# A change to a kernel

A Trainium2 kernel in raw Bass. Each change is traced through the code before it is run; then its result is given, and at the end why.

## The inputs

From the reference program:

~~~python
kernel_name = 'mk_adj_preln_d1_adj_r2_8334d9'
_drawn_inputs = setup_inputs
def setup_inputs(seed: int=0):
    np.random.seed(seed)
    _w = jnp.asarray
    def _rec_inputs():
        import jax
        import jax.numpy as jnp
        _gk = jax.random.key(seed)
        x = -0.0005207 + 1.001 * jax.random.normal(jax.random.fold_in(_gk, 1), (16, 512, 128), jnp.float32)
        _a = jax.random.bernoulli(jax.random.fold_in(_gk, 2), 0.0078125, (16, 512, 512))
        _a = jnp.logical_or(_a, jnp.swapaxes(_a, -1, -2))
        _a = jnp.logical_or(_a, jnp.eye(512, dtype=bool))
        adj = _a.astype(jnp.int32)
        return (x, adj)
    x, adj = _rec_inputs()
    def _L0_gnn_setup():
        import jax, jax.numpy as jnp
        import numpy as np
        BS, N, D, R = (16, 256, 128, 2)
        key = jax.random.key(seed)
        ks = jax.random.split(key, 9)
        s = 1.0 / np.sqrt(D)
        return {'encoded_spans': jax.random.normal(ks[0], (BS, N, D), dtype=jnp.float32), 'w_rel1': jax.random.normal(ks[1], (R, D, D), dtype=jnp.float32) * s, 'w_root1': jax.random.normal(ks[2], (D, D), dtype=jnp.float32) * s, 'b1': jnp.zeros((D,), dtype=jnp.float32), 'w_rel2': jax.random.normal(ks[3], (R, D, D), dtype=jnp.float32) * s, 'w_root2': jax.random.normal(ks[4], (D, D), dtype=jnp.float32) * s, 'b2': jnp.zeros((D,), dtype=jnp.float32), 'aug_adj': jax.random.randint(ks[5], (BS, N, N), 0, 16, dtype=jnp.int64), 'punct_graph': jax.random.randint(ks[6], (BS, N, N), 0, 16, dtype=jnp.int64)}
    _L0_gnn_all = _L0_gnn_setup()
    _L0_gnn_in = {k: v for k, v in _L0_gnn_all.items() if k in ('w_rel1', 'w_root1', 'b1', 'w_rel2', 'w_root2', 'b2')}
    del _L0_gnn_all
    return {'x': x, 'adj': adj, 'L0_gnn_w_rel1': _L0_gnn_in['w_rel1'], 'L0_gnn_w_root1': _L0_gnn_in['w_root1'], 'L0_gnn_b1': _L0_gnn_in['b1'], 'L0_gnn_w_rel2': _L0_gnn_in['w_rel2'], 'L0_gnn_w_root2': _L0_gnn_in['w_root2'], 'L0_gnn_b2': _L0_gnn_in['b2']}
def setup_inputs(seed=0):
    import zlib
    import numpy as np
    out = dict(_drawn_inputs(seed))
    spreads = {'L0_gnn_b1': (0.0, 0.1), 'L0_gnn_b2': (0.0, 0.1)}
    factors = {}
    for name, (base, spread) in spreads.items():
        noise = np.random.default_rng([zlib.crc32(name.encode()), seed]).standard_normal(out[name].shape)
        drawn = base * np.exp(spread * noise) if base else spread * noise
        out[name] = jnp.asarray(drawn.astype(out[name].dtype))
    for name, factor in factors.items():
        out[name] = (out[name] * factor).astype(out[name].dtype)
    return out
~~~

## The kernel

This version passes the check below. Parts that the changes do not touch are left out, as marked.

~~~python
from contextlib import ExitStack
import concourse.bass as bass
from concourse import mybir
F32 = mybir.dt.float32
F32R = mybir.dt.float32r
BF16 = mybir.dt.bfloat16
I32 = mybir.dt.int32
ALU = mybir.AluOpType
ACT = mybir.ActivationFunctionType
P = 128
EPS = 1e-5
def graph_block_kernel(nc, x, adj, w_rel1, w_root1, b1, w_rel2, w_root2, b2, out):
    BATCHES, N, D = x.shape
    K = N // P
    assert D == P and N == K * P and K % 2 == 0
    ADJ, MASKS, TWO = 3, 5, 2
    PROMPT = 2
    WEIGHT_LOADS = 3
    EMPTY_REL, REL, ROOT = 0, 1, 2
    adj_rows = adj.rearrange("b (k p) j -> b p k j", p=P)
    x_rows = x.rearrange("b (k p) d -> b p k d", p=P)
    out_rows = out.rearrange("b (k p) d -> b p k d", p=P)
    rdeg_all = nc.dram_tensor("rdeg_all", [BATCHES, N], F32).ap()
    LAST = BATCHES - 1
    def has(b):
        return 0 <= b < BATCHES
    def columns(half):
        return slice(0, N) if half is None else slice(half * N // 2, (half + 1) * N // 2)
    def blocks(half):
        return slice(0, K) if half is None else slice(half * K // 2, (half + 1) * K // 2)
    def upto(b, half):
        return b + 1 if half is None else b + 1 + half
    with ExitStack() as ctx:
        def sb(name, shape, dt):
            return ctx.enter_context(nc.sbuf_tensor(name, shape, dt))
        def sbs(name, count, shape, dt):
            return [sb(f"{name}{i}", shape, dt) for i in range(count)]
        def psum(name, shape, dt):
            return ctx.enter_context(nc.psum_tensor(name, shape, dt))
        def sem(name):
            return ctx.enter_context(nc.semaphore(name))
        x_all = sb("x_all", [P, BATCHES * K, D], F32)
        adj_in = sbs("adj_in", ADJ, [P, K, N], I32)
        mask = sbs("mask", MASKS, [P, K, N], F32R)
        weights = sb("weights", [P, 2, 3, D], F32)
        weights_hi = sb("weights_hi", [P, 2, 2, D], F32R)
# ... lines 47 to 52 left out
        ones = sb("ones", [P, 1], BF16)
        ident = sb("ident", [P, P], F32)
        minus_half = sb("minus_half", [P, K], F32)
        minus_one = sb("minus_one", [P, K], F32)
        eps = sb("eps", [P, K], F32)
        block_stats = sbs("block_stats", TWO, [P, K, 6], F32)
        mean_var = sbs("mean_var", TWO, [P, K, 2], F32)
        var_eps = sbs("var_eps", TWO, [P, K], F32)
        neg_mean = sbs("neg_mean", TWO, [P, K], F32)
        rstd = sbs("rstd", TWO, [P, K], F32)
        shift = sbs("shift", TWO, [P, K], F32)
        h0 = sbs("h0", TWO, [P, K, D], F32)
        h0_hi = sbs("h0_hi", TWO, [P, K, D], F32R)
        h0_lo = sbs("h0_lo", TWO, [P, K, D], F32R)
        h0T_hi = sbs("h0T_hi", TWO, [P, N], F32R)
        h0T_lo = sbs("h0T_lo", TWO, [P, N], F32R)
        minus_h1_hi = sbs("minus_h1_hi", TWO, [P, K, D], F32R)
        minus_h1_lo = sbs("minus_h1_lo", TWO, [P, K, D], F32R)
        minus_h1T = sbs("minus_h1T", TWO, [P, N], F32)
        minus_h1T_hi = sbs("minus_h1T_hi", TWO, [P, N], F32R)
        minus_h1T_lo = sbs("minus_h1T_lo", TWO, [P, N], F32R)
        minus_h2T = sbs("minus_h2T", TWO, [P, N], F32)
        expT = [sb(f"expT_l{i}", [P, N], F32) for i in range(2)]
        nT = [sbs(f"nT_l{i}_", TWO, [P, N], F32) for i in range(2)]
        nT_hi = [sbs(f"nT_hi_l{i}_", TWO, [P, N], F32R) for i in range(2)]
        nT_lo = [sbs(f"nT_lo_l{i}_", TWO, [P, N], F32R) for i in range(2)]
        deg = sbs("deg", TWO, [P, K], F32)
        rdeg = sbs("rdeg", PROMPT, [P, K], F32)
        rdegT = sbs("rdegT", TWO, [K, P], F32)
        rdeg_row = sbs("rdeg_row", MASKS, [P, N], F32)
        out_sb = sbs("out_sb", TWO, [P, K, D], F32)
        agg_ps = [psum(f"agg_ps_l{i}", [P, N], F32) for i in range(2)]
        v_ps = [psum(f"v_ps_l{i}", [P, N], F32) for i in range(2)]
        h0T_ps = psum("h0T_ps", [P, N], F32)
        minus_h1_ps = psum("minus_h1_ps", [P, K, D], F32)
        minus_h2_ps = psum("minus_h2_ps", [P, K, D], F32)
        deg_ps = psum("deg_ps", [P, N], F32)
        x_loaded = [sem(f"x_loaded{i}") for i in range(BATCHES)]
        adj_loaded = [[sem(f"adj_loaded{i}_{half}") for half in range(2)] for i in range(ADJ)]
        out_stored = [sem(f"out_stored{i}") for i in range(TWO)]
        weights_loaded = [sem(f"weights_loaded_l{i}") for i in range(2)]
        constants_set = sem("constants_set")
        ident_zeroed = sem("ident_zeroed")
        var_eps_done = sem("var_eps_done")
        neg_mean_done = sem("neg_mean_done")
# ... lines 98 to 110 left out
        n_done = [sem(f"n_done_l{i}") for i in range(2)]
        n_hi_done = [sem(f"n_hi_done_l{i}") for i in range(2)]
        n_lo_done = [sem(f"n_lo_done_l{i}") for i in range(2)]
        exp_done = [sem(f"exp_done_l{i}") for i in range(2)]
        clipped_done = [sem(f"clipped_done_l{i}") for i in range(2)]
        h_done = [sem(f"h_done_l{i}") for i in range(2)]
        agg_done = [sem(f"agg_done_l{i}") for i in range(2)]
        linear_done = [sem(f"linear_done_l{i}") for i in range(2)]
        weights_hi_done = sem("weights_hi_done")
        weights_lo_done = sem("weights_lo_done")
        empty_relation_done = sem("empty_relation_done")
        bias_done = sem("bias_done")
        mask_done = sem("mask_done")
        block_stats_done = sem("block_stats_done")
        stats_done = sem("stats_done")
        deg_summed = sem("deg_summed")
        deg_done = sem("deg_done")
        deg_transposed = sem("deg_transposed")
        rdeg_done = sem("rdeg_done")
        rdeg_spread = sem("rdeg_spread")
        rdeg_row_done = sem("rdeg_row_done")
        rdeg_saved = [sem(f"rdeg_saved{i}") for i in range(TWO)]
        rdeg_row_loaded = [sem(f"rdeg_row_loaded{i}") for i in range(MASKS)]
        minus_bias_done = sem("minus_bias_done")
        h0_transposed = sem("h0_transposed")
        h1_transposed = sem("h1_transposed")
        h2_transposed = sem("h2_transposed")
        out_done = sem("out_done")
        def wait(eng, semaphore, count):
            if count > 0:
                eng.wait_ge(semaphore, count)
        def x_block(b, k):
            return x_all[:, b * K + k, :]
        def transfers(b, buffers):
            return len(range(b, PROMPT - 1, -buffers))
        block = ctx.enter_context(nc.Block())
        @block.sync
        def _(sp):
            def load_x(b):
                sp.dma_start(x_all[:, b * K:(b + 1) * K, :], x_rows[b]).then_inc(x_loaded[b], 16)
            def load_adj(b, half):
                wait(sp, mask_done, 2 * (b - ADJ + 1))
                sp.dma_start(adj_in[b % ADJ][:, blocks(half), :], adj_rows[b][:, blocks(half), :]
                             ).then_inc(adj_loaded[b % ADJ][half], 16)
            def load_weights(layer):
                rel, root, b = ((w_rel1, w_root1, b1), (w_rel2, w_root2, b2))[layer]
                sp.dma_start(weights[:, layer, EMPTY_REL:REL + 1, :], rel.rearrange("r d e -> d r e")
                             ).then_inc(weights_loaded[layer], 16)
                sp.dma_start(weights[:, layer, ROOT, :], root).then_inc(weights_loaded[layer], 16)
                sp.dma_start(bias_in[:, layer:layer + 1], b.rearrange("(p a) -> p a", a=1)
                             ).then_inc(weights_loaded[layer], 16)
            def store(b, half=None):
                sp.wait_ge(out_done, upto(b, half))
                sp.dma_start(out_rows[b][:, blocks(half), :], out_sb[b % TWO][:, blocks(half), :]
                             ).then_inc(out_stored[b % TWO], 16)
            def save_rdeg(b):
                sp.wait_ge(rdeg_done, b + 1)
                sp.dma_start(rdeg_all[b].rearrange("(c q) -> c q", q=P), rdegT[b % TWO][:]
                             ).then_inc(rdeg_saved[b % TWO], 16)
            def spread_rdeg(b):
                sp.wait_ge(rdeg_saved[b % TWO], 16 * transfers(b, TWO))
                wait(sp, n_done[1], b - MASKS + 1)
                sp.dma_start(rdeg_row[b % MASKS][:], rdeg_all[b:b + 1, :].to_broadcast([P, N])
                             ).then_inc(rdeg_row_loaded[b % MASKS], 16)
            def step(s):
                load_adj(s, 1)
                save_rdeg(s - 1)
                load_adj(s + 2, 0)
                load_x(s + 3)
                spread_rdeg(s - 1)
                store(s - 6)
            load_x(0)
            load_adj(0, 0)
            load_adj(0, 1)
# ... lines 185 to 254 left out
            for i in range(TWO):
                sp.wait_ge(out_stored[i], 16 * (BATCHES // TWO + (i == LAST % TWO)))
        @block.tensor
        def _(pe):
            def multiply_empty_relation(layer):
                pe.wait_ge(weights_loaded[layer], 16 * WEIGHT_LOADS)
                pe.wait_ge(constants_set, 1)
                wait(pe, bias_done, layer)
                nc.tensor.matmul(v_ps[1][:, layer:layer + 1], weights[:, layer, EMPTY_REL, :], zeros[:],
                                 start=True, stop=True).then_inc(empty_relation_done, 1)
            def raise_clock():
                pe.wait_ge(constants_set, 1)
                for i in range(28):
                    nc.tensor.transpose(deg_ps[:, i % K * P:(i % K + 1) * P], ident[:], ident[:])
            def aggregate_first_hi(half):
                if half == 0:
                    pe.wait_ge(h0_hi_half_done, 1)
                    pe.wait_ge(mask_done, 1)
                else:
                    pe.wait_ge(h0_hi_done, 1)
                    pe.wait_ge(mask_done, 2)
                for k in range(half * K // 2, (half + 1) * K // 2):
                    nc.tensor.matmul(agg_ps[0][:], h0_hi[0][:, k, :], mask[0][:, k, :], start=(k == 0), stop=False)
            def aggregate_hi(layer, b, h_hi, h_hi_done, half=None):
                bank = agg_ps[0] if half == 1 else agg_ps[layer]
                if half == 1:
                    pe.wait_ge(n_done[0], b + 1)
                else:
                    wait(pe, n_done[layer], b)
                pe.wait_ge(h_hi_done, b + 1)
                pe.wait_ge(mask_done, 2 * (b + 1))
                c = columns(half)
                for k in range(K):
                    nc.tensor.matmul(bank[:, c], h_hi[b % TWO][:, k, :], mask[b % MASKS][:, k, c],
                                     start=(k == 0), stop=False)
            def aggregate_lo(layer, b, h_lo, h_lo_done, half=None):
                bank = agg_ps[0] if half == 1 else agg_ps[layer]
                pe.wait_ge(h_lo_done, b + 1)
                c = columns(half)
                for k in range(K):
                    mm = nc.tensor.matmul(bank[:, c], h_lo[b % TWO][:, k, :], mask[b % MASKS][:, k, c],
                                          start=False, stop=(k == K - 1))
                mm.then_inc(agg_done[layer], 1)
            def root_hi(layer, b, hT_hi, hT_hi_done, half=None):
                if b == 0:
                    pe.wait_ge(weights_lo_done, layer + 1)
                    if layer == 1:
                        pe.wait_ge(bias_done, 2)
                bank = v_ps[0] if half == 1 else v_ps[layer]
                if half == 1:
                    pe.wait_ge(h_done[0], b + 1)
                else:
                    wait(pe, h_done[layer], b)
                pe.wait_ge(hT_hi_done, b + 1)
                c = columns(half)
                for w in (weights_hi, weights_lo):
                    nc.tensor.matmul(bank[:, c], w[:, layer, ROOT - REL, :], hT_hi[b % TWO][:, c],
                                     start=(w is weights_hi), stop=False)
            def root_lo(layer, b, hT_lo, hT_lo_done, half=None):
                bank = v_ps[0] if half == 1 else v_ps[layer]
                pe.wait_ge(hT_lo_done, b + 1)
                c = columns(half)
                nc.tensor.matmul(bank[:, c], weights_hi[:, layer, ROOT - REL, :], hT_lo[b % TWO][:, c],
                                 start=False, stop=False)
            def rel_hi(layer, b, half=None):
                bank = v_ps[0] if half == 1 else v_ps[layer]
                pe.wait_ge(n_hi_done[layer], upto(b, half))
                c = columns(half)
                for w in (weights_hi, weights_lo):
                    nc.tensor.matmul(bank[:, c], w[:, layer, 0, :], nT_hi[layer][b % TWO][:, c],
                                     start=False, stop=False)
            def rel_lo(layer, b, half=None):
                bank = v_ps[0] if half == 1 else v_ps[layer]
                pe.wait_ge(n_lo_done[layer], upto(b, half))
                c = columns(half)
                nc.tensor.matmul(bank[:, c], weights_hi[:, layer, 0, :], nT_lo[layer][b % TWO][:, c],
                                 start=False, stop=True).then_inc(linear_done[layer], 1)
            def sum_degrees(b):
                pe.wait_ge(mask_done, 2 * (b + 1))
                pe.wait_ge(constants_set, 1)
                wait(pe, rdeg_done, b)
                wait(pe, rdeg_row_done, min(b, PROMPT))
                halves = mask[b % MASKS][:].bitcast(BF16).rearrange("p k (j t) -> p k j t", t=2)
                for c in range(K):
                    for k in range(K):
                        mm = nc.tensor.matmul(deg_ps[:, c:c + 1], halves[:, k, c * P:(c + 1) * P, 1], ones[:],
                                              start=(k == 0), stop=(k == K - 1))
                mm.then_inc(deg_summed, 1)
            def transpose_degree(b):
                pe.wait_ge(deg_done, b + 1)
                nc.tensor.transpose(deg_ps[0:K, P:2 * P], deg[b % TWO][:], ident[:]).then_inc(deg_transposed, 1)
            def spread_first_rdeg(b):
                pe.wait_ge(rdeg_done, b + 1)
                for c in range(K):
                    mm = nc.tensor.transpose(deg_ps[:, c * P:(c + 1) * P],
                                             rdeg[b][:, c:c + 1].to_broadcast([P, P]), ident[:])
                mm.then_inc(rdeg_spread, 1)
            def transpose_h0(b):
                pe.wait_ge(constants_set, 1)
                pe.wait_ge(h0_done, b + 1)
                wait(pe, h0T_lo_done, b)
                for k in range(K):
                    mm = nc.tensor.transpose(h0T_ps[:, k * P:(k + 1) * P], h0[b % TWO][:, k, :], ident[:])
                mm.then_inc(h0_transposed, 1)
            def transpose_h1(b):
                pe.wait_ge(h_done[0], b + 1)
                wait(pe, h1_lo_done, b)
                for k in range(K):
                    mm = nc.tensor.transpose(minus_h1_ps[:, k, :], minus_h1T[b % TWO][:, k * P:(k + 1) * P], ident[:])
                mm.then_inc(h1_transposed, 1)
            def transpose_h2(b, half=None):
                bank = minus_h1_ps if half == 1 else minus_h2_ps
                pe.wait_ge(h_done[1], upto(b, half))
                if half == 1:
                    pe.wait_ge(h1_lo_done, b + 1)
                else:
                    wait(pe, out_done, b)
                for k in range(K)[blocks(half)]:
                    mm = nc.tensor.transpose(bank[:, k, :], minus_h2T[b % TWO][:, k * P:(k + 1) * P], ident[:])
                mm.then_inc(h2_transposed, 1)
            def step(s):
                sum_degrees(s)
                transpose_h0(s)
                aggregate_lo(0, s - 1, h0_lo, h0_lo_done)
                root_hi(1, s - 3, minus_h1T_hi, h1T_hi_done)
                transpose_degree(s)
                transpose_h2(s - 4)
                transpose_h1(s - 2)
                root_lo(1, s - 3, minus_h1T_lo, h1T_lo_done)
                root_hi(0, s - 1, h0T_hi, h0T_hi_done)
                rel_hi(1, s - 3)
                aggregate_hi(1, s - 2, minus_h1_hi, h1_hi_done)
                rel_lo(1, s - 3)
                rel_hi(0, s - 1)
                root_lo(0, s - 1, h0T_lo, h0T_lo_done)
                aggregate_lo(1, s - 2, minus_h1_lo, h1_lo_done)
                rel_lo(0, s - 1)
                aggregate_hi(0, s, h0_hi, h0_hi_done)
            raise_clock()
            sum_degrees(0)
            transpose_h0(0)
            aggregate_first_hi(0)
            spread_first_rdeg(0)
            aggregate_first_hi(1)
            multiply_empty_relation(0)
            aggregate_lo(0, 0, h0_lo, h0_lo_done)
            sum_degrees(1)
            root_hi(0, 0, h0T_hi, h0T_hi_done)
            transpose_h0(1)
            spread_first_rdeg(1)
            root_lo(0, 0, h0T_lo, h0T_lo_done)
            aggregate_hi(0, 1, h0_hi, h0_hi_done)
            multiply_empty_relation(1)
            sum_degrees(2)
            rel_hi(0, 0)
            aggregate_lo(0, 1, h0_lo, h0_lo_done)
            transpose_degree(2)
            rel_lo(0, 0)
            transpose_h0(2)
            aggregate_hi(0, 2, h0_hi, h0_hi_done)
            aggregate_lo(0, 2, h0_lo, h0_lo_done)
            root_hi(0, 1, h0T_hi, h0T_hi_done)
            transpose_h1(0)
            root_lo(0, 1, h0T_lo, h0T_lo_done)
            rel_hi(0, 1)
            aggregate_hi(1, 0, minus_h1_hi, h1_hi_done)
            rel_lo(0, 1)
            aggregate_lo(1, 0, minus_h1_lo, h1_lo_done)
            root_hi(1, 0, minus_h1T_hi, h1T_hi_done)
            sum_degrees(3)
            transpose_h0(3)
            transpose_degree(3)
            root_lo(1, 0, minus_h1T_lo, h1T_lo_done)
            rel_hi(1, 0)
            transpose_h1(1)
            root_hi(0, 2, h0T_hi, h0T_hi_done)
            rel_lo(1, 0)
            root_lo(0, 2, h0T_lo, h0T_lo_done)
            aggregate_hi(1, 1, minus_h1_hi, h1_hi_done)
            rel_hi(0, 2)
            aggregate_lo(1, 1, minus_h1_lo, h1_lo_done)
            rel_lo(0, 2)
            aggregate_hi(0, 3, h0_hi, h0_hi_done)
            for s in range(4, 14):
                step(s)
            sum_degrees(14)
            aggregate_lo(0, 13, h0_lo, h0_lo_done)
            root_hi(1, 11, minus_h1T_hi, h1T_hi_done)
            transpose_h2(10)
            transpose_degree(14)
            transpose_h1(12)
            transpose_h0(14)
            root_lo(1, 11, minus_h1T_lo, h1T_lo_done)
            root_hi(0, 13, h0T_hi, h0T_hi_done)
            rel_hi(1, 11)
            aggregate_hi(1, 12, minus_h1_hi, h1_hi_done)
            rel_lo(1, 11)
            rel_hi(0, 13)
            root_lo(0, 13, h0T_lo, h0T_lo_done)
            aggregate_lo(1, 12, minus_h1_lo, h1_lo_done)
            rel_lo(0, 13)
            sum_degrees(15)
            aggregate_hi(0, 14, h0_hi, h0_hi_done)
            root_hi(1, 12, minus_h1T_hi, h1T_hi_done)
            aggregate_lo(0, 14, h0_lo, h0_lo_done)
            transpose_degree(15)
            transpose_h0(15)
            transpose_h2(11)
            root_lo(1, 12, minus_h1T_lo, h1T_lo_done)
            rel_hi(1, 12)
            root_hi(0, 14, h0T_hi, h0T_hi_done)
            transpose_h1(13)
            rel_lo(1, 12)
            root_lo(0, 14, h0T_lo, h0T_lo_done)
            rel_hi(0, 14)
            aggregate_hi(1, 13, minus_h1_hi, h1_hi_done)
            rel_lo(0, 14)
            aggregate_lo(1, 13, minus_h1_lo, h1_lo_done)
            transpose_h2(12)
            aggregate_hi(0, 15, h0_hi, h0_hi_done)
            root_hi(1, 13, minus_h1T_hi, h1T_hi_done)
            aggregate_lo(0, 15, h0_lo, h0_lo_done)
            root_hi(0, 15, h0T_hi, h0T_hi_done)
# ... lines 478 to 508 left out
        def _(act):
            def round_h1(b):
                act.wait_ge(h1_transposed, b + 1)
                wait(act, agg_done[1], b - 1)
                nc.scalar.activation(minus_h1_hi[b % TWO][:], minus_h1_ps[:], ACT.Copy).then_inc(h1_hi_done, 1)
            def copy_first_rdeg(b):
                act.wait_ge(rdeg_spread, b + 1)
                nc.scalar.activation(rdeg_row[b][:], deg_ps[:], ACT.Copy).then_inc(rdeg_row_done, 1)
            def normalise_first(half):
                act.wait_ge(rstd_done, 1)
                for k in range(half * K // 2, (half + 1) * K // 2):
                    a = nc.scalar.activation(h0[0][:, k, :], x_block(0, k), ACT.Relu,
                                             bias=shift[0][:, k:k + 1], scale=rstd[0][:, k:k + 1])
                a.then_inc((h0_half_done, h0_done)[half], 1)
            def round_first_h0(half):
                act.wait_ge((h0_half_done, h0_done)[half], 1)
                nc.scalar.activation(h0_hi[0][:, blocks(half), :], h0[0][:, blocks(half), :], ACT.Copy
                                     ).then_inc((h0_hi_half_done, h0_hi_done)[half], 1)
            def normalise(b):
                act.wait_ge(rstd_done, b + 1)
                wait(act, h0_transposed, b - 1)
                wait(act, h0_lo_done, b - 1)
                for k in range(K):
                    a = nc.scalar.activation(h0[b % TWO][:, k, :], x_block(b, k), ACT.Relu,
                                             bias=shift[b % TWO][:, k:k + 1], scale=rstd[b % TWO][:, k:k + 1])
                a.then_inc(h0_done, 1)
            def round_h0(b):
                act.wait_ge(h0_done, b + 1)
                wait(act, agg_done[0], b - 1)
                nc.scalar.activation(h0_hi[b % TWO][:], h0[b % TWO][:], ACT.Copy).then_inc(h0_hi_done, 1)
            def round_h0T(b):
                act.wait_ge(h0_transposed, b + 1)
                wait(act, linear_done[0], b - 1)
                nc.scalar.activation(h0T_hi[b % TWO][:], h0T_ps[:], ACT.Copy).then_inc(h0T_hi_done, 1)
            def round_h1T(b):
                act.wait_ge(h_done[0], b + 1)
                wait(act, linear_done[1], b - 1)
                nc.scalar.activation(minus_h1T_hi[b % TWO][:], minus_h1T[b % TWO][:], ACT.Copy).then_inc(h1T_hi_done, 1)
            def round_n(layer, b, half=None):
                act.wait_ge(n_done[layer], upto(b, half))
                wait(act, linear_done[layer], b - 1)
                c = columns(half)
                nc.scalar.activation(nT_hi[layer][b % TWO][:, c], nT[layer][b % TWO][:, c], ACT.Copy
                                     ).then_inc(n_hi_done[layer], 1)
            def exp(layer, b, half=None):
                if b == 0:
                    act.wait_ge(bias_done, layer + 1)
                act.wait_ge(linear_done[layer], upto(b, half))
                c = columns(half)
                wait(act, h_done[layer], b)
                nc.scalar.activation(expT[layer][:, c], (v_ps[0] if half == 1 else v_ps[layer])[:, c], ACT.Exp, bias=bias[:, layer:layer + 1],
                                     scale=(1.0, -1.0)[layer]).then_inc(exp_done[layer], 1)
            def clip_exp(layer, b, half=None):
                act.wait_ge(exp_done[layer], upto(b, half))
                c = columns(half)
                nc.scalar.activation(expT[layer][:, c], expT[layer][:, c], ACT.Relu, bias=1.0, scale=-1.0
                                     ).then_inc(clipped_done[layer], 1)
            def round_weights(layer):
                act.wait_ge(weights_loaded[layer], 16 * WEIGHT_LOADS)
                nc.scalar.activation(weights_hi[:, layer, :, :], weights[:, layer, REL:ROOT + 1, :], ACT.Copy
                                     ).then_inc(weights_hi_done, 1)
            act.wait_ge(constants_set, 1)
            nc.scalar.activation(exp_of_zero[:], zeros[:], ACT.Exp)
            def step(s):
                round_h0T(s)
                round_n(1, s - 3)
                round_h0(s)
                round_h1(s - 2)
                round_n(0, s - 1)
                round_h1T(s - 2)
                normalise(s + 1)
                exp(1, s - 3)
                clip_exp(1, s - 3)
                exp(0, s - 1)
                clip_exp(0, s - 1)
# ... lines 584 to 670 left out
            clip_exp(1, LAST, 1)
        @block.vector
        def _(dve):
            def add_bias(layer):
                dve.wait_ge(empty_relation_done, layer + 1)
                nc.vector.tensor_tensor(bias[:, layer:layer + 1], v_ps[1][:, layer:layer + 1],
                                        bias_in[:, layer:layer + 1], ALU.add).then_inc(bias_done, 1)
                if layer == 0:
                    dve.wait_ge(bias_done, 1)
                    nc.vector.tensor_scalar(minus_bias[:], bias[:, 0:1], -1.0, None, ALU.mult).then_inc(minus_bias_done, 1)
            def rest_h1(b):
                dve.wait_ge(h1_hi_done, b + 1)
                wait(dve, agg_done[1], b - 1)
                nc.vector.tensor_tensor(minus_h1_lo[b % TWO][:], minus_h1_ps[:], minus_h1_hi[b % TWO][:].bitcast(F32), ALU.subtract
                                        ).then_inc(h1_lo_done, 1)
            def divide_by_degree(layer, b, half=None):
                dve.wait_ge(agg_done[layer], upto(b, half))
                if b < PROMPT:
                    dve.wait_ge(rdeg_row_done, b + 1)
                else:
                    dve.wait_ge(rdeg_row_loaded[b % MASKS], 16 * transfers(b, MASKS))
                wait(dve, n_lo_done[layer], b - 1)
                c = columns(half)
                nc.vector.tensor_tensor(nT[layer][b % TWO][:, c], (agg_ps[0] if half == 1 else agg_ps[layer])[:, c],
                                        rdeg_row[b % MASKS][:, c], ALU.mult).then_inc(n_done[layer], 1)
            def rest_last_n(half):
                dve.wait_ge(n_hi_done[1], upto(LAST, half))
                wait(dve, linear_done[1], LAST - 1)
                c = columns(half)
                nc.vector.tensor_tensor(nT_lo[1][LAST % TWO][:, c], nT[1][LAST % TWO][:, c],
                                        nT_hi[1][LAST % TWO][:, c].bitcast(F32), ALU.subtract).then_inc(n_lo_done[1], 1)
            def rest_h0T(b):
                dve.wait_ge(h0T_hi_done, b + 1)
                wait(dve, linear_done[0], b - 1)
                nc.vector.tensor_tensor(h0T_lo[b % TWO][:], h0T_ps[:], h0T_hi[b % TWO][:].bitcast(F32), ALU.subtract
                                        ).then_inc(h0T_lo_done, 1)
            def make_mask(b, half):
                dve.wait_ge(adj_loaded[b % ADJ][half], 16 * (b // ADJ + 1))
                wait(dve, agg_done[1], b - MASKS + 1)
                nc.vector.tensor_scalar(mask[b % MASKS][:, blocks(half), :], adj_in[b % ADJ][:, blocks(half), :],
                                        1.0, None, ALU.is_equal).then_inc(mask_done, 1)
            def statistics(b):
                dve.wait_ge(x_loaded[b], 16)
                wait(dve, stats_done, b - 1)
                for k in range(K):
                    bn = nc.vector.bn_stats(block_stats[b % TWO][:, k, :], x_block(b, k))
                bn.then_inc(block_stats_done, 1)
            def mean_and_variance(b):
                dve.wait_ge(block_stats_done, b + 1)
                wait(dve, rstd_done, b - 1)
                for k in range(K):
                    bn = nc.vector.bn_aggr(mean_var[b % TWO][:, k, :], block_stats[b % TWO][:, k, :])
                bn.then_inc(stats_done, 1)
            def minus_elu(layer, b, minus_hT, half=None):
                if b == 0 and layer == 0:
                    dve.wait_ge(minus_bias_done, 1)
                dve.wait_ge(clipped_done[layer], upto(b, half))
                c = columns(half)
                if layer == 0:
                    wait(dve, h1_transposed, b - 1)
                    wait(dve, h1T_lo_done, b - 1)
                else:
                    wait(dve, h2_transposed, b - 1)
                nc.vector.scalar_tensor_tensor(minus_hT[b % TWO][:, c], (v_ps[0] if half == 1 else v_ps[layer])[:, c],
                                               minus_bias[:] if layer == 0 else bias[:, 1:2], expT[layer][:, c],
                                               ALU.subtract, ALU.min, reverse0=(layer == 0)).then_inc(h_done[layer], 1)
            def clamp_degree(b):
                dve.wait_ge(deg_summed, b + 1)
                wait(dve, deg_transposed, b - TWO - PROMPT + 1)
                nc.vector.tensor_scalar(deg[b % TWO][:], deg_ps[:, 0:K], 1.0, None, ALU.max).then_inc(deg_done, 1)
            def invert_degree(b):
                if b < PROMPT:
                    dve.wait_ge(deg_done, b + 1)
                    nc.vector.reciprocal(rdeg[b][:], deg[b % TWO][:]).then_inc(rdeg_done, 1)
                else:
                    dve.wait_ge(deg_transposed, b - PROMPT + 1)
                    wait(dve, rdeg_saved[b % TWO], 16 * transfers(b - TWO, TWO))
                    nc.vector.reciprocal(rdegT[b % TWO][:], deg_ps[0:K, P:2 * P]).then_inc(rdeg_done, 1)
            def add_x(b, half=None):
                bank = minus_h1_ps if half == 1 else minus_h2_ps
                dve.wait_ge(h2_transposed, upto(b, half))
                wait(dve, out_stored[b % TWO], 16 * (b // TWO))
                nc.vector.tensor_tensor(out_sb[b % TWO][:, blocks(half), :],
                                        x_all[:, b * K:(b + 1) * K, :][:, blocks(half), :],
                                        bank[:, blocks(half), :], ALU.subtract).then_inc(out_done, 1)
            def step(s):
                mean_and_variance(s)
                divide_by_degree(1, s - 5)
                minus_elu(1, s - 6, minus_h2T)
                clamp_degree(s - 2)
                minus_elu(0, s - 4, minus_h1T)
                statistics(s + 1)
                invert_degree(s - 2)
                divide_by_degree(0, s - 3)
                make_mask(s - 1, 0)
                rest_h1(s - 4)
                add_x(s - 6)
                rest_h0T(s - 2)
                make_mask(s - 1, 1)
            statistics(0)
            mean_and_variance(0)
            make_mask(0, 0)
            make_mask(0, 1)
            statistics(1)
            clamp_degree(0)
            mean_and_variance(1)
            invert_degree(0)
            rest_h0T(0)
            make_mask(1, 0)
            make_mask(1, 1)
            statistics(2)
            clamp_degree(1)
            invert_degree(1)
            mean_and_variance(2)
            divide_by_degree(0, 0)
            add_bias(0)
            make_mask(2, 0)
            make_mask(2, 1)
            clamp_degree(2)
            rest_h0T(1)
            statistics(3)
            divide_by_degree(0, 1)
            mean_and_variance(3)
            invert_degree(2)
            add_bias(1)
            statistics(4)
            minus_elu(0, 0, minus_h1T)
            rest_h0T(2)
            mean_and_variance(4)
            statistics(5)
            rest_h1(0)
            make_mask(3, 0)
            make_mask(3, 1)
            mean_and_variance(5)
            divide_by_degree(1, 0)
            clamp_degree(3)
            minus_elu(0, 1, minus_h1T)
            statistics(6)
            invert_degree(3)
            divide_by_degree(0, 2)
            make_mask(4, 0)
            rest_h1(1)
            rest_h0T(3)
            make_mask(4, 1)
            mean_and_variance(6)
            divide_by_degree(1, 1)
            minus_elu(1, 0, minus_h2T)
            clamp_degree(4)
            minus_elu(0, 2, minus_h1T)
            statistics(7)
            add_x(0)
            invert_degree(4)
            divide_by_degree(0, 3)
            make_mask(5, 0)
            rest_h1(2)
            rest_h0T(4)
            make_mask(5, 1)
            for s in range(7, 14):
                step(s)
            divide_by_degree(1, 9)
            statistics(15)
            minus_elu(1, 8, minus_h2T)
            clamp_degree(12)
            minus_elu(0, 10, minus_h1T)
            invert_degree(12)
            mean_and_variance(14)
            divide_by_degree(0, 11)
            mean_and_variance(15)
            make_mask(13, 0)
            rest_h1(10)
            add_x(8)
            rest_h0T(12)
            make_mask(13, 1)
            divide_by_degree(1, 10)
            make_mask(14, 0)
            minus_elu(1, 9, minus_h2T)
            clamp_degree(13)
            minus_elu(0, 11, minus_h1T)
            invert_degree(13)
            make_mask(14, 1)
            divide_by_degree(0, 12)
            rest_h1(11)
            add_x(9)
            rest_h0T(13)
            make_mask(15, 0)
            divide_by_degree(1, 11)
            minus_elu(1, 10, minus_h2T)
            minus_elu(0, 12, minus_h1T)
            clamp_degree(14)
            make_mask(15, 1)
            divide_by_degree(0, 13)
            invert_degree(14)
            rest_h1(12)
            add_x(10)
            divide_by_degree(1, 12)
            minus_elu(1, 11, minus_h2T)
            rest_h0T(14)
            clamp_degree(15)
            invert_degree(15)
            minus_elu(0, 13, minus_h1T)
            divide_by_degree(0, 14)
            add_x(11)
            rest_h1(13)
            minus_elu(1, 12, minus_h2T)
            rest_h0T(15)
            add_x(12)
            divide_by_degree(1, 13)
            minus_elu(0, 14, minus_h1T)
            divide_by_degree(0, 15)
            rest_h1(14)
            minus_elu(1, 13, minus_h2T)
            divide_by_degree(1, 14)
            minus_elu(0, 15, minus_h1T)
            add_x(13)
            rest_h1(15)
            minus_elu(1, 14, minus_h2T)
            divide_by_degree(1, LAST, 0)
# ... lines 888 to 896 left out
        def _(pool):
# ... lines 898 to 901 left out
            nc.gpsimd.memset(zeros[:], 0.0)
            nc.gpsimd.memset(ident[:], 0.0).then_inc(ident_zeroed, 1)
            pool.wait_ge(ident_zeroed, 1)
            nc.gpsimd.affine_select(out=ident[:], in_=ident[:], compare_op=ALU.not_equal, fill=1.0, base=0,
                                    pattern=[[-1, P]], channel_multiplier=1).then_inc(constants_set, 1)
            def inverse_deviation(b):
# ... lines 908 to 920 left out
            def rest_h0(b):
                pool.wait_ge(h0_hi_done, b + 1)
                wait(pool, agg_done[0], b - 1)
                nc.gpsimd.tensor_tensor(h0_lo[b % TWO][:], h0[b % TWO][:], h0_hi[b % TWO][:].bitcast(F32),
                                        ALU.subtract).then_inc(h0_lo_done, 1)
            def rest_h1T(b):
                pool.wait_ge(h1T_hi_done, b + 1)
                wait(pool, linear_done[1], b - 1)
                nc.gpsimd.tensor_tensor(minus_h1T_lo[b % TWO][:], minus_h1T[b % TWO][:], minus_h1T_hi[b % TWO][:].bitcast(F32),
                                        ALU.subtract).then_inc(h1T_lo_done, 1)
            def rest_n(layer, b):
                pool.wait_ge(n_hi_done[layer], b + 1)
                wait(pool, linear_done[layer], b - 1)
                nc.gpsimd.tensor_tensor(nT_lo[layer][b % TWO][:], nT[layer][b % TWO][:],
                                        nT_hi[layer][b % TWO][:].bitcast(F32), ALU.subtract
                                        ).then_inc(n_lo_done[layer], 1)
            def rest_weights(layer):
                pool.wait_ge(weights_hi_done, layer + 1)
                nc.gpsimd.tensor_tensor(weights_lo[:, layer, :, :], weights[:, layer, REL:ROOT + 1, :],
                                        weights_hi[:, layer, :, :].bitcast(F32), ALU.subtract
                                        ).then_inc(weights_lo_done, 1)
            def step(s):
                rest_h0(s)
                rest_h1T(s - 2)
                inverse_deviation(s + 2)
                rest_n(1, s - 2)
                rest_n(0, s)
# ... lines 948 to 985 left out
_INS = ['x', 'adj', 'L0_gnn_w_rel1', 'L0_gnn_w_root1', 'L0_gnn_b1', 'L0_gnn_w_rel2', 'L0_gnn_w_root2', 'L0_gnn_b2']
def kernel(**inputs):
# ... lines 988 to 993 left out
    for name in _INS:
        a = _np.ascontiguousarray(inputs[name])
        arrays[f"in_{name}_dram"] = a
        args.append(nc.dram_tensor(f"in_{name}_dram", a.shape, _mybir.dt.from_np(a.dtype), kind="ExternalInput").ap())
    out = nc.dram_tensor("out_dram", inputs["x"].shape, _mybir.dt.float32, kind="ExternalOutput").ap()
# ... lines 999 to 1002 left out
~~~

## The check

Each version is built for the chip and then run in the instruction-level simulator with its race detector on. The run must end, and the outputs must be finite and agree with the reference within bounds. A version can fail by a data race, a semaphore race, a deadlock, NaN or inf, wrong values, a read of memory that it has not written, or a refusal by the build. The simulator fills memory that was never written with NaN and refuses most reads of bytes that still belong to an earlier tile.

## Change 1, to the kernel above

~~~diff
--- before.py
+++ after.py
@@ -77,7 +77,7 @@
         nT_hi = [sbs(f"nT_hi_l{i}_", TWO, [P, N], F32R) for i in range(2)]
         nT_lo = [sbs(f"nT_lo_l{i}_", TWO, [P, N], F32R) for i in range(2)]
         deg = sbs("deg", TWO, [P, K], F32)
-        rdeg = sbs("rdeg", PROMPT, [P, K], F32)
+        rdeg = sbs("rdeg", TWO, [P, K], F32)
         rdegT = sbs("rdegT", TWO, [K, P], F32)
         rdeg_row = sbs("rdeg_row", MASKS, [P, N], F32)
         out_sb = sbs("out_sb", TWO, [P, K, D], F32)
@@ -125,8 +125,9 @@
         stats_done = sem("stats_done")
         deg_summed = sem("deg_summed")
         deg_done = sem("deg_done")
-        deg_transposed = sem("deg_transposed")
+        rdeg_transposed = sem("rdeg_transposed")
         rdeg_done = sem("rdeg_done")
+        rdegT_done = sem("rdegT_done")
         rdeg_spread = sem("rdeg_spread")
         rdeg_row_done = sem("rdeg_row_done")
         rdeg_saved = [sem(f"rdeg_saved{i}") for i in range(TWO)]
@@ -164,7 +165,7 @@
                 sp.dma_start(out_rows[b][:, blocks(half), :], out_sb[b % TWO][:, blocks(half), :]
                              ).then_inc(out_stored[b % TWO], 16)
             def save_rdeg(b):
-                sp.wait_ge(rdeg_done, b + 1)
+                sp.wait_ge(rdegT_done, b - PROMPT + 1)
                 sp.dma_start(rdeg_all[b].rearrange("(c q) -> c q", q=P), rdegT[b % TWO][:]
                              ).then_inc(rdeg_saved[b % TWO], 16)
             def spread_rdeg(b):
@@ -332,22 +333,22 @@
             def sum_degrees(b):
                 pe.wait_ge(mask_done, 2 * (b + 1))
                 pe.wait_ge(constants_set, 1)
-                wait(pe, rdeg_done, b)
                 wait(pe, rdeg_row_done, min(b, PROMPT))
+                wait(pe, rdegT_done, b - PROMPT)
                 halves = mask[b % MASKS][:].bitcast(BF16).rearrange("p k (j t) -> p k j t", t=2)
                 for c in range(K):
                     for k in range(K):
                         mm = nc.tensor.matmul(deg_ps[:, c:c + 1], halves[:, k, c * P:(c + 1) * P, 1], ones[:],
                                               start=(k == 0), stop=(k == K - 1))
                 mm.then_inc(deg_summed, 1)
-            def transpose_degree(b):
-                pe.wait_ge(deg_done, b + 1)
-                nc.tensor.transpose(deg_ps[0:K, P:2 * P], deg[b % TWO][:], ident[:]).then_inc(deg_transposed, 1)
+            def transpose_rdeg(b):
+                pe.wait_ge(rdeg_done, b + 1)
+                nc.tensor.transpose(deg_ps[0:K, P:2 * P], rdeg[b % TWO][:], ident[:]).then_inc(rdeg_transposed, 1)
             def spread_first_rdeg(b):
                 pe.wait_ge(rdeg_done, b + 1)
                 for c in range(K):
                     mm = nc.tensor.transpose(deg_ps[:, c * P:(c + 1) * P],
-                                             rdeg[b][:, c:c + 1].to_broadcast([P, P]), ident[:])
+                                             rdeg[b % TWO][:, c:c + 1].to_broadcast([P, P]), ident[:])
                 mm.then_inc(rdeg_spread, 1)
             def transpose_h0(b):
                 pe.wait_ge(constants_set, 1)
@@ -377,7 +378,7 @@
                 transpose_h0(s)
                 aggregate_lo(0, s - 1, h0_lo, h0_lo_done)
                 root_hi(1, s - 3, minus_h1T_hi, h1T_hi_done)
-                transpose_degree(s)
+                transpose_rdeg(s)
                 transpose_h2(s - 4)
                 transpose_h1(s - 2)
                 root_lo(1, s - 3, minus_h1T_lo, h1T_lo_done)
@@ -408,7 +409,7 @@
             sum_degrees(2)
             rel_hi(0, 0)
             aggregate_lo(0, 1, h0_lo, h0_lo_done)
-            transpose_degree(2)
+            transpose_rdeg(2)
             rel_lo(0, 0)
             transpose_h0(2)
             aggregate_hi(0, 2, h0_hi, h0_hi_done)
@@ -423,7 +424,7 @@
             root_hi(1, 0, minus_h1T_hi, h1T_hi_done)
             sum_degrees(3)
             transpose_h0(3)
-            transpose_degree(3)
+            transpose_rdeg(3)
             root_lo(1, 0, minus_h1T_lo, h1T_lo_done)
             rel_hi(1, 0)
             transpose_h1(1)
@@ -441,7 +442,7 @@
             aggregate_lo(0, 13, h0_lo, h0_lo_done)
             root_hi(1, 11, minus_h1T_hi, h1T_hi_done)
             transpose_h2(10)
-            transpose_degree(14)
+            transpose_rdeg(14)
             transpose_h1(12)
             transpose_h0(14)
             root_lo(1, 11, minus_h1T_lo, h1T_lo_done)
@@ -457,7 +458,7 @@
             aggregate_hi(0, 14, h0_hi, h0_hi_done)
             root_hi(1, 12, minus_h1T_hi, h1T_hi_done)
             aggregate_lo(0, 14, h0_lo, h0_lo_done)
-            transpose_degree(15)
+            transpose_rdeg(15)
             transpose_h0(15)
             transpose_h2(11)
             root_lo(1, 12, minus_h1T_lo, h1T_lo_done)
@@ -736,16 +737,17 @@
                                                ALU.subtract, ALU.min, reverse0=(layer == 0)).then_inc(h_done[layer], 1)
             def clamp_degree(b):
                 dve.wait_ge(deg_summed, b + 1)
-                wait(dve, deg_transposed, b - TWO - PROMPT + 1)
+                wait(dve, rdeg_done, b - TWO + 1)
                 nc.vector.tensor_scalar(deg[b % TWO][:], deg_ps[:, 0:K], 1.0, None, ALU.max).then_inc(deg_done, 1)
             def invert_degree(b):
-                if b < PROMPT:
-                    dve.wait_ge(deg_done, b + 1)
-                    nc.vector.reciprocal(rdeg[b][:], deg[b % TWO][:]).then_inc(rdeg_done, 1)
-                else:
-                    dve.wait_ge(deg_transposed, b - PROMPT + 1)
-                    wait(dve, rdeg_saved[b % TWO], 16 * transfers(b - TWO, TWO))
-                    nc.vector.reciprocal(rdegT[b % TWO][:], deg_ps[0:K, P:2 * P]).then_inc(rdeg_done, 1)
+                dve.wait_ge(deg_done, b + 1)
+                wait(dve, rdeg_spread, min(b - TWO + 1, PROMPT))
+                wait(dve, rdeg_transposed, b - TWO - PROMPT + 1)
+                nc.vector.reciprocal(rdeg[b % TWO][:], deg[b % TWO][:]).then_inc(rdeg_done, 1)
+            def copy_rdegT(b):
+                dve.wait_ge(rdeg_transposed, b - PROMPT + 1)
+                wait(dve, rdeg_saved[b % TWO], 16 * transfers(b - TWO, TWO))
+                nc.vector.tensor_copy(rdegT[b % TWO][:], deg_ps[0:K, P:2 * P]).then_inc(rdegT_done, 1)
             def add_x(b, half=None):
                 bank = minus_h1_ps if half == 1 else minus_h2_ps
                 dve.wait_ge(h2_transposed, upto(b, half))
@@ -758,9 +760,10 @@
                 divide_by_degree(1, s - 5)
                 minus_elu(1, s - 6, minus_h2T)
                 clamp_degree(s - 2)
+                invert_degree(s - 2)
                 minus_elu(0, s - 4, minus_h1T)
                 statistics(s + 1)
-                invert_degree(s - 2)
+                copy_rdegT(s - 2)
                 divide_by_degree(0, s - 3)
                 make_mask(s - 1, 0)
                 rest_h1(s - 4)
@@ -787,11 +790,12 @@
             make_mask(2, 0)
             make_mask(2, 1)
             clamp_degree(2)
+            invert_degree(2)
             rest_h0T(1)
             statistics(3)
             divide_by_degree(0, 1)
             mean_and_variance(3)
-            invert_degree(2)
+            copy_rdegT(2)
             add_bias(1)
             statistics(4)
             minus_elu(0, 0, minus_h1T)
@@ -804,9 +808,10 @@
             mean_and_variance(5)
             divide_by_degree(1, 0)
             clamp_degree(3)
+            invert_degree(3)
             minus_elu(0, 1, minus_h1T)
             statistics(6)
-            invert_degree(3)
+            copy_rdegT(3)
             divide_by_degree(0, 2)
             make_mask(4, 0)
             rest_h1(1)
@@ -816,10 +821,11 @@
             divide_by_degree(1, 1)
             minus_elu(1, 0, minus_h2T)
             clamp_degree(4)
+            invert_degree(4)
             minus_elu(0, 2, minus_h1T)
             statistics(7)
             add_x(0)
-            invert_degree(4)
+            copy_rdegT(4)
             divide_by_degree(0, 3)
             make_mask(5, 0)
             rest_h1(2)
@@ -831,8 +837,9 @@
             statistics(15)
             minus_elu(1, 8, minus_h2T)
             clamp_degree(12)
+            invert_degree(12)
             minus_elu(0, 10, minus_h1T)
-            invert_degree(12)
+            copy_rdegT(12)
             mean_and_variance(14)
             divide_by_degree(0, 11)
             mean_and_variance(15)
@@ -845,8 +852,9 @@
             make_mask(14, 0)
             minus_elu(1, 9, minus_h2T)
             clamp_degree(13)
+            invert_degree(13)
             minus_elu(0, 11, minus_h1T)
-            invert_degree(13)
+            copy_rdegT(13)
             make_mask(14, 1)
             divide_by_degree(0, 12)
             rest_h1(11)
@@ -857,9 +865,10 @@
             minus_elu(1, 10, minus_h2T)
             minus_elu(0, 12, minus_h1T)
             clamp_degree(14)
+            invert_degree(14)
             make_mask(15, 1)
             divide_by_degree(0, 13)
-            invert_degree(14)
+            copy_rdegT(14)
             rest_h1(12)
             add_x(10)
             divide_by_degree(1, 12)
@@ -867,6 +876,7 @@
             rest_h0T(14)
             clamp_degree(15)
             invert_degree(15)
+            copy_rdegT(15)
             minus_elu(0, 13, minus_h1T)
             divide_by_degree(0, 14)
             add_x(11)
~~~

### Trace

1. Hunks in order.
   - `rdeg` is sized by `TWO` rather than `PROMPT`; both are 2.
   - Semaphore `deg_transposed` becomes `rdeg_transposed`; `rdegT_done` is new.
   - `save_rdeg` waits on `rdegT_done` at b - 1 instead of `rdeg_done` at b + 1.
   - `sum_degrees` drops `wait(pe, rdeg_done, b)` and gains `wait(pe, rdegT_done, b - PROMPT)`. It writes bank `deg_ps`.
   - `transpose_degree` becomes `transpose_rdeg`, which reads `rdeg[b % TWO]` instead of `deg[b % TWO]`. `spread_first_rdeg` indexes modulo `TWO`.
   - PE call sites are renamed: 2, 3, `step`, 14, 15.
   - `clamp_degree` waits on `rdeg_done`. `invert_degree` always goes `deg` to `rdeg`. New `copy_rdegT` goes from `deg_ps[0:K, P:2 * P]` to `rdegT`.
   - On the vector queue, `invert_degree` moves up beside `clamp_degree`, and `copy_rdegT` takes its old place.

2. Are all calls paired? The inverts run for 0 and 1 (unchanged), then 2, 3, 4, then `step(s)` for s = 7..13 gives b = 5..11, then 12, 13, 14, 15: sixteen, in order. The copies run for 2, 3, 4, 5..11, 12..15: fourteen. PE transposes run for 2, 3, 4..13, 14, 15: fourteen. So after graph b, `rdeg_done` is b + 1, and `rdeg_transposed` and `rdegT_done` are each b - 1. The waits written as `b - PROMPT + 1` equal b - 1 and name exactly graph b.

3. Is `rdeg` written before it is read? `transpose_rdeg(2)` waits `rdeg_done` >= 3, met only by `invert_degree(2)` writing `rdeg[0]`. `spread_first_rdeg(0)` and `(1)` wait 1 and 2, for slots 0 and 1. The reciprocal reads `deg` behind `dve.wait_ge(deg_done, b + 1)`, so the same-engine read-after-write has its semaphore, which the Trainium skill's VectorE page requires since DRAIN is not a visibility fence.

4. Can `invert_degree` overwrite `rdeg` too early?
   - b = 2 overwrites slot 0, read by `spread_first_rdeg(0)`: `min(b - TWO + 1, PROMPT)` is 1, so `rdeg_spread` >= 1 covers it.
   - b = 3 waits for 2, covering slot 1.
   - b = 4 overwrites what `transpose_rdeg(2)` read: `b - TWO - PROMPT + 1` = 1, exactly that transpose.
   - b = 10 waits for 7, which is graph 8; b = 15 waits for 12, graph 13.
   
   Each increment is attached to a PE instruction, and the spread's to its last transpose; matmuls complete in order.

5. Can `clamp_degree` overwrite `deg` too early? The only reader left is the reciprocal. For b = 2 the wait is `rdeg_done` >= 1, for b = 15 it is 14, both graph b - 2. The old PE reader is gone, so dropping `deg_transposed` there removes nothing still needed.

6. Bank `deg_ps`: does the removed `wait(pe, rdeg_done, b)` leave PE writing while another engine reads?
   - b = 1: `rdeg_row_done` >= 1 requires ACT's `copy_first_rdeg(0)`, after `rdeg_spread` 1, after `rdeg_done` 1, after the clamp of graph 0. Both readers have finished.
   - b = 2: `rdeg_row_done` >= 2 gives the same chain through graph 1.
   - b = 3: `rdegT_done` >= 1 is `copy_rdegT(2)`, after `rdeg_transposed` 1, after `rdeg_done` 3, after `deg_done` 3.
   - b = 15: 13 is `copy_rdegT(14)`, likewise.
   
   The removed order is implied every time.

7. Other accesses to the bank. `transpose_rdeg(b)` writes columns 128..255, rows 0..3, while `clamp_degree(b)` reads columns 0..3 of the same bank. Disjoint columns still collide by the Trainium skill's PSUM page, so an order is needed: `pe.wait_ge(rdeg_done, b + 1)` follows the reciprocal, which follows `deg_done` b + 1. `copy_rdegT(b)` reads only after the transpose's completion, and the next PE writer of the bank is `sum_degrees(b + 1)`, which waits for that copy. The transposes before `step(4)` also follow their own sums. ACT reads this bank in the printed code only in `copy_first_rdeg`, closed in step 6.

8. `rdegT`. `copy_rdegT(2)` and `(3)` have transfers(0) and transfers(1) = 0, so no wait, and no earlier writer. `copy_rdegT(4)` waits `rdeg_saved[0]` >= 16, the save of graph 2. b = 15 waits 16 * transfers(13) = 16 * 6 on slot 1: the saves of 3, 5, 7, 9, 11, 13. `save_rdeg(15)` waits `rdegT_done` >= 14, exactly its copy. With one save at a time in flight per slot semaphore (the next needs the copy that waited for the full count), no increments are mixed.

9. Legality: `tensor_copy` [4, 128] fp32 from PSUM to SBUF on VectorE is allowed, one PSUM input. The transpose input is [128, 4] fp32 and output [4, 128] fp32, as shapes before. `rdeg` keeps its size, and the semaphore count grows by one. Semaphore lines 98 to 110 are left out, so the total cannot be formed; the printed lists are far below 256.

10. Deadlock: does anything wait earlier than before? The copies sit exactly where the old inverts waited on the transpose, and `sum_degrees(b)` still waits for the instruction in that place. The moved inverts add waits on `rdeg_spread` and older transposes. For b = 2, `spread_first_rdeg(0)` precedes `sum_degrees(2)` on PE, and `clamp_degree(2)` already needed that sum. For b = 3, `spread_first_rdeg(1)` precedes `sum_degrees(2)` too. For b >= 4, `copy_rdegT(b - 2)` earlier on the vector queue already waited for the same transpose.

11. PE side: `transpose_rdeg(b)` now needs `invert_degree(b)`, directly behind `clamp_degree(b)` with no outside wait left open. At the tail, `copy_rdegT(15)` needs `transpose_rdeg(15)`, behind `root_hi(1, 12)`, which needs `h1T_hi_done` 13 and so `minus_elu(0, 12)`, issued earlier on the vector queue. `aggregate_lo(0, 14)` comes from `mask` 14 and `h0_lo` 14, made without the copy. The SP and ACT prologue and tail lines are partly left out, but no wait position on them moves by the printed hunks.

12. Values: transposing 1/max(deg, 1) and copying gives the same [4, 128] as inverting after the transpose. Degrees are at least 1 by the clamp, so the reciprocal is finite. The DRAM row, its order and `spread_rdeg` are unchanged.

13. Weighing: no unordered pair, count mismatch or cycle was found. The riskiest new access is the PE read of `rdeg[b % TWO]` against the later overwrite, closed by `wait(dve, rdeg_transposed, b - TWO - PROMPT + 1)`; the bank is closed by `wait(pe, rdegT_done, b - PROMPT)`. The forecast is a pass.

Verdict before the run: it passes the check (chance of passing: 94 in 100).

### Result

The version passed the check. It also gave the right result on a Trainium2 chip.

## Why change 1 passed

A near version deadlocked:

~~~text
DeadlockException: Deadlock detected!
simulate(): machine quiescent with 37 timeline(s) still parked — deadlock:
  core 0 I-106: parked on SemWait { wait: SyncWait { sync_type: semaphore, id: 170, ant_name: Some("rdegT_done"), wait_mode: sem_ge_imm, wait_value: Some(4), wait_reg: None }, receive_overhead_ns: 0 }
  core 0 I-1863: parked on SemWait { wait: SyncWait { sync_type: semaphore, id: 181, ant_name: Some("h0_transposed"), wait_mode: sem_ge_imm, wait_value: Some(7), wait_reg: None }, receive_overhead_ns: 4 }
[cut]
~~~

From that version to this one:

~~~diff
--- before.py
+++ after.py
@@ -761,7 +761,8 @@
                 minus_elu(1, s - 6, minus_h2T)
                 clamp_degree(s - 2)
+                invert_degree(s - 2)
                 minus_elu(0, s - 4, minus_h1T)
                 statistics(s + 1)
-                invert_degree(s - 2)
+                copy_rdegT(s - 2)
                 divide_by_degree(0, s - 3)
                 make_mask(s - 1, 0)
~~~

The change splits one call in two: `invert_degree` now only fills `rdeg`, and `copy_rdegT` alone increments `rdegT_done`. Two readers count it: `sum_degrees(b)` with `wait(pe, rdegT_done, b - PROMPT)` and `save_rdeg(b)` with `sp.wait_ge(rdegT_done, b - PROMPT + 1)`. Every graph from 2 on therefore needs its copy in the vector queue. In the loop `for s in range(7, 14)` the line `copy_rdegT(s - 2)` in `step` supplies graphs 5 to 11.

The near version lacked that line and kept `invert_degree(s - 2)` in the old place. Its copies of 2, 3 and 4 raise `rdegT_done` to 3, and no graph from 5 to 11 adds to it. The message shows I-106 parked on `rdegT_done` >= 4. Both `save_rdeg(5)` and `sum_degrees(6)` wait for 4; the message does not say which I-106 is. With `sum_degrees(6)` stopped on PE, `transpose_h0(6)` behind it cannot raise `h0_transposed` to 7, which is the value I-1863 waits for.

The deciding rule comes from the code and the message: a wait for a count needs that many increments that can be reached.

With the copy in place, its read of `deg_ps` follows `rdeg_transposed`, and the next sum waits for the copy.

The trace in hindsight. Step 2 decided it: it counted the copies as 2, 3, 4, 5..11 and 12..15, fourteen, against fourteen PE transposes, so every `rdegT_done` wait up to 14 can be met. Step 10 placed those copies where the old inverts stood, and steps 6 and 7 closed the shared bank. The near run confirms that the middle stretch, 5..11, was the one to count. Steps 9 and 11 touched left-out lines: the semaphore total, and parts of the SP and ACT queues. The result settles those doubts for this version, and the chip run gave the right result too.

To carry over. When one call is split in two and a new semaphore moves to the second half, count the new call at every place the old one stood, the loop body included, against each wait on that semaphore.
